# A change to a kernel

A Trainium2 kernel in raw Bass. Each change is traced through the code before it is run; then its result is given, and at the end why.

## The inputs

The reference program's inputs, by name, type and shape:

~~~text
x: float32 [64, 64, 256]
cond_1024: float32 [64, 256]
L0_cond_Wx: float32 [256, 1024]
L0_cond_Wh: float32 [256, 1024]
L0_cond_b: float32 [1024]
L0_ffn_w_gate: float32 [768, 256]
L0_ffn_w_up: float32 [768, 256]
L0_ffn_w_down: float32 [256, 768]
L1_cond_Wx: float32 [256, 256]
L1_cond_Wh: float32 [256, 256]
L1_cond_b: float32 [256]
L1_ffn_router_w: float32 [256, 8]
L1_ffn_router_b: float32 [8]
L1_ffn_sw1: float32 [256, 512]
L1_ffn_sb1: float32 [512]
L1_ffn_sw2: float32 [512, 256]
L1_ffn_sb2: float32 [256]
L1_ffn_rw1: float32 [8, 256, 512]
L1_ffn_rb1: float32 [8, 512]
L1_ffn_rw2: float32 [8, 512, 256]
L1_ffn_rb2: float32 [8, 256]
~~~

## The kernel

This version passes the check below. Parts that the changes do not touch are left out, as marked.

~~~python
from contextlib import ExitStack
import concourse.bass as bass
from concourse import mybir
ALU = mybir.AluOpType
ACT = mybir.ActivationFunctionType
AX = mybir.AxisListType
F32 = mybir.dt.float32
F16 = mybir.dt.float16
I16 = mybir.dt.int16
U16 = mybir.dt.uint16
I32 = mybir.dt.int32
U32 = mybir.dt.uint32
ds = bass.ds
P = 128
N = 64
T = 64
D = 256
KD = D // P
SC = KD * N
TILES = T // 2
GATES = 4 * D
# ... lines 22 to 24 left out
HT = H1 // P
E = 8
SLOTS = E + 1
SUPERS = 8
SUPER_T = T // SUPERS
CH = 4
PAIRS = TILES // 2
NEXT = ((0, 1), (2, 3), (4,), (5,))
RNN_FROM = 5
UP_LEAD = 3
RNN_SLOTS = 3
EARLY = (PAIRS - RNN_FROM) * RNN_SLOTS
LAG = 3
# ... lines 38 to 44 stand in the diff
BLOCKS = CH * IT
WBLK = 32
PIECES = 3 * I0 // P
QMAX = 32767.0
TINY = 1e-12
WS = 256.0
BIAS_SLOTS0 = GATES // P
BIAS_SLOTS1 = D // P
GATE_ORDER = [2, 3, 0, 1, 6, 7, 4, 5]
XRING = 4
AHEAD = XRING - 1
STEPS = 2 * XRING
# ... lines 57 to 65 left out
HALVES = 2
UROWS = HALVES * P
UNITS = T * N * TOP_K // UROWS + E - 1
DUMMY = E - 1
ROW = 2 * D + 2 * (SLOTS + 1)
W_AT = D
DST_AT = D + SLOTS
RING = 4
TURNS = -(-UNITS // RING)
LAST = UNITS - RING * (TURNS - 1)
NOWHERE = 1.0e6
K_DST, K_LANE, K_BASE, K_UNIT = 0, TILES, TILES + HALVES, TILES + HALVES + E
K_TRASH = K_UNIT + UNITS
K_ORDER = K_TRASH + RING * HALVES
K_COLS = K_ORDER + E
def mixed_layers(nc, a, rows_dram, out):
    with ExitStack() as ctx:
        def sb(name, shape, dt):
            return ctx.enter_context(nc.sbuf_tensor(name, shape, dt))
        def sem(name):
            return ctx.enter_context(nc.semaphore(name))
        ps = ctx.enter_context(nc.psum_tensor("ps", [P, 8, 512], F32))
        big = sb("big", [P, BLOCKS * BLOCK], F32)
        big16 = big[:, :].bitcast(F16)
        xn = sb("xn", [P, TILES, D], F32)
# ... lines 91 to 95 left out
        wt_h = sb("wt_h", [P, PIECES, D], F16)
        wt_l = sb("wt_l", [P, PIECES, D], F16)
        rx_h = sb("rx_h", [P, KD * D], F16)
        rx_l = sb("rx_l", [P, KD * D], F16)
        rh_h = sb("rh_h", [P, KD * D], F16)
        rh_l = sb("rh_l", [P, KD * D], F16)
# ... lines 102 to 116 left out
        b1_n = sb("b1_n", [SLOTS * HT, P], F32)
        b1_t = sb("b1_t", [P, SLOTS * HT], F32)
        b2_raw = sb("b2_raw", [3 * SLOTS, D], F32)
        b2_x = sb("b2_x", [3 * SLOTS, D], F16)
# ... lines 121 to 126 left out
        before = sb("before", [P, E, E], F32)
# ... lines 128 to 135 left out
        cond_n = tmp[0:N, 0:D]
# ... lines 137 to 141 left out
        b2_hi = cstate[0:3 * SLOTS, 0:D // 2].bitcast(F16)
# ... lines 143 to 148 left out
        wn = part(4096, PIECES * D).rearrange("p (q c) -> p q c", c=D)
        wx_raw = part(8704, 2048)
        wh_raw = part(10752, 2048)
# ... lines 152 to 177 left out
        def h1(part_, ht):
            at = H1_AT + part_ * 2048 + ht * 512
# ... lines 180 to 193 left out
        tail32 = spare[:, 1424:1424 + RING * HALVES * (SLOTS + 1)].rearrange("p (u h c) -> p u h c", u=RING, h=HALVES)
        xtail = spare[:, 1424:1424 + RING * HALVES * (SLOTS + 1)].bitcast(F16).rearrange("p (u h c) -> p u h c", u=RING, h=HALVES)
        tiles_i = spare[:, 144:144 + E].bitcast(I32)
        fill_i = spare[:, 152:152 + HALVES * E].bitcast(U32)
        dst_i = spare[:, 176:176 + HALVES * RING].bitcast(U32)
# ... lines 199 to 201 left out
        UNIT_AT = H1_AT + 2 * HT * 512
        xrt = [big16[:, UNIT_AT + u * XT:UNIT_AT + (u + 1) * XT] for u in range(RING)]
        H = HT * UROWS
        H1R_AT = UNIT_AT + RING * XT
        h1r = [big16[:, H1R_AT + 2 * u * H:H1R_AT + 2 * (u + 1) * H] for u in range(2)]
        w9t = [big16[0:3 * SLOTS, H1R_AT + c * 512:H1R_AT + (c + 1) * 512] for c in range(SUPERS)]
        hfr = [tmp[:, 2048 + u * H:2048 + (u + 1) * H] for u in range(2)]
        yr = [tmp[:, u * HALVES * D:(u + 1) * HALVES * D] for u in range(RING)]
        reached = spare[:, 640:640 + UNITS * E].rearrange("p (i e) -> p i e", e=E)
        square = spare[:, 1504:1568].rearrange("p (e j) -> p e j", j=E)
        d_cond, d_wx, d_wh, d_b, d_rnn, d_moe_small, d_base = (
            sem(s) for s in ("d_cond", "d_wx", "d_wh", "d_b", "d_rnn", "d_moe_small", "d_base"))
        d_stage = [sem(f"d_stage{i}") for i in range(2)]
        d_x2 = [sem(f"d_x2_{i}") for i in range(4)]
        d_ffn = [sem(f"d_ffn{i}") for i in range(3)]
        d_x = [sem(f"d_x{i}") for i in range(len(X_CHUNKS) - 1)]
# ... lines 218 to 223 stand in the diff
        f_done, ig_done, o_done = sem("f_done"), sem("ig_done"), sem("o_done")
        f_tanh, ig_tanh, o_tanh, c_tanh = sem("f_tanh"), sem("ig_tanh"), sem("o_tanh"), sem("c_tanh")
        fc_done, ig_prod, c_done, hs_done, hmax_done = (
            sem(s) for s in ("fc_done", "ig_prod", "c_done", "hs_done", "hmax_done"))
        x_high, x_low, x_used = sem("x_high"), sem("x_low"), sem("x_used")
        bias_ps, bias_kept, fig_preset, o_preset = (
            sem(s) for s in ("bias_ps", "bias_kept", "fig_preset", "o_preset"))
        x_turned = [sem(f"x_turned{i}") for i in range(XRING)]
        wq_step = sem("wq_step")
        w_tr, wt_hi_done, wt_lo_done = sem("w_tr"), sem("wt_hi_done"), sem("wt_lo_done")
        m_col, m_row, m_top, m_all, m_step = (sem(s) for s in ("m_col", "m_row", "m_top", "m_all", "m_step"))
# ... lines 235 to 251 left out
        table, result_go = sem("table"), sem("result_go")
        u_load = [sem(f"u_load{i}") for i in range(RING)]
        u_turned = [sem(f"u_turned{i}") for i in range(RING)]
        u_out = [sem(f"u_out{i}") for i in range(RING)]
        u_up, u_gelu, u_hi, u_lo, u_down, u_y, u_dst = (
            sem(s) for s in ("u_up", "u_gelu", "u_hi", "u_lo", "u_down", "u_y", "u_dst"))
# ... lines 258 to 269 left out
        TABLE_STEPS = 11 + 16 + HALVES
# ... lines 271 to 286 left out
        def w0_parts():
            for hi, lo, raw, scale in ((wx_h, wx_l, wx_raw, WS), (wh_h, wh_l, wh_raw, WS / 2)):
                hv, lv, rv = (v.rearrange("p (k c) -> p k c", k=KD) for v in (hi, lo, raw))
                for c0, c1, f in ((0, 3 * D, 0.5), (3 * D, 4 * D, 1.0)):
                    yield hv[:, :, c0:c1], lv[:, :, c0:c1], rv[:, :, c0:c1], scale * f
        x_dram = a["x"]
        out_rows = out[0:T * N, :].rearrange("(n j tt) d -> tt n j d", tt=2, n=N)
        block = ctx.enter_context(nc.Block())
        @block.sync
        def _(sp):
            sp.dma_start(cond_n[:, :], a["cond_1024"]).then_inc(d_cond, 16)
            def load_x(i):
                j0, j1 = X_CHUNKS[i:i + 2]
                for tt in range(2):
# ... lines 301 to 307 stand in the diff
                sp.wait_ge(x_low, j + 1)
                if j >= XRING:
                    sp.wait_ge(x_used, j - XRING + 1)
# ... lines 311 to 319 stand in the diff
            load_x(3)
            sp.dma_start(wn[:, 0:IT, :], a["L0_ffn_w_gate"].rearrange("(q p) c -> p q c", p=P)).then_inc(d_ffn[0], 16)
            turn_x(4)
            for j in range(5, 12):
                turn_x(j)
            load_x(4)
            turn_x(12)
            sp.dma_start(wn[:, IT:2 * IT, :], a["L0_ffn_w_up"].rearrange("(q p) c -> p q c", p=P)).then_inc(d_ffn[1], 16)
            turn_x(13)
            sp.dma_start(wn[:, 2 * IT:3 * IT, :].rearrange("p (o s) c -> p o (s c)", o=KD),
                         a["L0_ffn_w_down"].rearrange("(o p) c -> p o c", p=P)).then_inc(d_ffn[2], 16)
            for j in range(14, TILES):
                turn_x(j)
            for dst, name in ((rx_raw, "L1_cond_Wx"), (rh_raw, "L1_cond_Wh")):
                sp.dma_start(dst.rearrange("p (k c) -> p k c", k=KD),
                             a[name].rearrange("(k p) c -> p k c", p=P)).then_inc(d_rnn, 16)
            sp.dma_start(wr_raw[:, :].rearrange("p (k c) -> p k c", k=KD),
                         a["L1_ffn_router_w"].rearrange("(k p) c -> p k c", p=P)).then_inc(d_rnn, 16)
            sp.dma_start(rb_all[:, :], a["L1_ffn_router_b"].rearrange("(a e) -> a e", a=1).broadcast_to([P, E])).then_inc(d_rnn, 16)
            sp.dma_start(consts[:, :], a["consts"]).then_inc(d_const, 16)
            sp.dma_start(b1_n[0:E * HT, :], a["L1_ffn_rb1"].rearrange("e (h c) -> (e h) c", c=P)).then_inc(d_moe_small, 16)
            sp.dma_start(b1_n[E * HT:SLOTS * HT, :], a["L1_ffn_sb1"].rearrange("(h c) -> h c", c=P)).then_inc(d_moe_small, 16)
            for g in range(0, 3 * SLOTS, SLOTS):
                sp.dma_start(b2_raw[g:g + E, :], a["L1_ffn_rb2"]).then_inc(d_moe_small, 16)
                sp.dma_start(b2_raw[g + E:g + SLOTS, :], a["L1_ffn_sb2"].rearrange("(a c) -> a c", a=1)
# ... lines 345 to 347 left out
            def store_base(s):
                sp.wait_ge(added, 2 * s + 3)
                for tt in range(2):
                    sp.dma_start(out_rows[tt, :, 4 * s:4 * s + 4, :],
                                 xn[tt * N:(tt + 1) * N, 4 * s:4 * s + 4, :]).then_inc(d_base, 16)
            def load_part(i):
# ... lines 354 to 358 left out
                if i >= 2:
                    sp.wait_ge(e_lo, i - 1)
                sp.dma_start(stage[i % 2].rearrange("p (k c) -> p k c", k=HT if m else KD), src).then_inc(d_stage[i % 2], 16)
            for n in range(PAIRS):
                if n == RNN_FROM:
                    for early_ in (2, 3):
                        sp.wait_ge(d_x2[early_], 32)
                if n >= RNN_FROM - 1 and n - RNN_FROM + 1 < EARLY_PARTS:
                    load_part(n - RNN_FROM + 1)
                sp.wait_ge(x2_lo, n + 1)
                for dst, src in ((xh_t, x2h[x2_slot(n)]), (xl_t, x2l[x2_slot(n)])):
                    sp.dma_start_transpose(dst[:, 2 * n:2 * n + 2, :, :].rearrange("p j k c -> p (j k) c"),
# ... lines 371 to 373 left out
            for s in range(4):
                store_base(s)
            sp.wait_ge(table, TABLE_STEPS)
            sp.wait_ge(d_dummy, 16)
            for s in range(SUPERS):
                sp.wait_ge(d_rows[s], 128)
            def load(i, u):
                tile = sp.value_load(unit_i[0:1, 1, ds(i, 1)], min_val=0, max_val=E * REGION // UROWS + DUMMY - 1)
                sp.dma_start_transpose(xrt[u].bitcast(I16).rearrange("p (q r) -> p q r", r=UROWS),
                                       rows_dram.rearrange("(a r) c -> a r c", r=UROWS)[
                                           ds(tile, 1), :, 0:2 * D].rearrange("a r c -> (a r) c")).then_inc(u_turned[u], 16)
                sp.dma_start(xtail[:, u, :, :].bitcast(I16),
                             rows_dram.rearrange("(a h p) c -> p a h c", h=HALVES, p=P)[
                                 :, ds(tile, 1), :, 2 * D:ROW].rearrange("p a h c -> p (a h) c")).then_inc(u_load[u], 16)
            def refill(g, u):
                sp.wait_ge(u_dst, RING * g + u - RING + 1)
                load(RING * g + u, u)
            for e in range(E):
                sp.wait_ge(d_fill[e], 16 * HALVES)
            for i in range(E):
                if i < RING:
                    load(i, i)
                else:
                    refill(i // RING, i % RING)
                if i == RING - 1:
                    for s in range(4, SUPERS):
                        store_base(s)
            with sp.Fori(E // RING, TURNS - 1) as g:
                for u in range(RING):
                    refill(g, u)
            for u in range(LAST):
                refill(TURNS - 1, u)
            for u in range(RING):
                sp.wait_ge(u_out[u], OUT0 + 16 * HALVES * (TURNS if u < LAST else TURNS - 1))
        @block.gpsimd
        def _(pool):
            n = 0
            def step(ins):
                nonlocal n
                n += 1
                ins.then_inc(const_step, 1)
# ... lines 415 to 434 left out
            pool.dma_start(rows_dram.rearrange("(a p) c -> p a c", p=P)[:, E * REGION // P:, :],
                           empty.bitcast(I16).unsqueeze(1).broadcast_to([P, DUMMY * HALVES, ROW])).then_inc(d_dummy, 16)
            def to_rows(src, index, done):
                pool.indirect_dma_start(rows_dram[:, :], bass.IndirectOffsetOnAxis(index, 0), src, None,
                                        bounds_check=E * REGION - 1, oob_is_err=False).then_inc(done, 16)
            def superchunk_rows(s, between=None):
                b, first = s // 2, 4 * (s % 2)
# ... lines 442 to 444 left out
                for tt in range(first, first + 4):
                    for j in range(TOP_K):
                        to_rows(rows[:, tt, :].bitcast(I16), row_j[:, b % 2, tt, j:j + 1], d_rows[s])
                    if tt == first + 2 and between is not None:
                        pool.wait_ge(filled, HALVES)
                        fill(between)
            def fill(e):
                for h in range(HALVES):
                    to_rows(empty.bitcast(I16), fill_i[:, h * E + e:h * E + e + 1], d_fill[e])
            for s in range(SUPERS - 1):
                superchunk_rows(s)
            superchunk_rows(SUPERS - 1, 0)
            for e in range(1, E):
                fill(e)
# ... lines 459 to 472 stand in the diff
                                                oob_is_err=True, compute_op=ALU.add).then_inc(u_out[u], 16)
            for u in range(RING):
                pool.dma_start(out[T * N + u * UROWS:T * N + (u + 1) * UROWS, :].rearrange("(h p) d -> p h d", p=P),
                               empty32[:, 0:D].unsqueeze(1).broadcast_to([P, HALVES, D])).then_inc(u_out[u], OUT0)
            pool.wait_ge(table, TABLE_STEPS)
            pool.wait_ge(d_base, 16 * 2 * SUPERS)
            with pool.Fori(0, TURNS - 1) as g:
                results(g, RING)
            results(TURNS - 1, LAST)
        @block.tensor
        def _(pe):
            pe.wait_ge(const_step, 3)
            pe.wait_ge(d_cond, 16)
            for k in range(KD):
                mm = pe.transpose(ps[:, 6, k * N:(k + 1) * N], cond_n[:, k * P:(k + 1) * P], ident[0:N, 0:N])
            mm.then_inc(cond_t, 1)
# ... lines 489 to 491 left out
            def biases(par):
                for bank, s0, s1 in ((0, 0, 2), (2, 2, 6), (4, 6, 8)):
                    mm = pe.matmul(ps[:, bank + par, 0:(s1 - s0) * P], brow0, sel0[:, s0 * P:s1 * P], start=True, stop=False,
                                   skip_group_check=True)
                mm.then_inc(bias_ps, 1)
            def x_part(slot, par, half):
                for s in range(4 * half, 4 * half + 4):
                    g = GATE_ORDER[s]
                    for k in range(KD):
                        cols = slice(k * GATES + g * P, k * GATES + (g + 1) * P)
                        for w, h in ((wx_h, 0), (wx_l, 0), (wx_h, 1)):
                            mm = pe.matmul(gate_ps(par, s), w[:, cols], xt[:, slot, h, k, :], start=False, stop=False,
                                           skip_group_check=True)
                if half:
                    mm.then_inc(x_used, 1)
            def h_part(t, u, par):
                def products(pairs, low):
                    for s, k in pairs:
                        g = GATE_ORDER[s]
                        cols = slice(k * GATES + g * P, k * GATES + (g + 1) * P)
                        for w in ((wh_h,) if low else (wh_h, wh_l)):
                            mm = pe.matmul(gate_ps(par, s)[:, u * N:(u + 1) * N], w[:, cols], hb[:, u, low, k * N:(k + 1) * N],
                                           start=False, stop=low == 1, skip_group_check=True)
                    return mm
# ... lines 516 to 525 left out
            def lstm_turn(i, pieces, last):
                for r in range(STEPS):
# ... lines 528 to 535 left out
                    for n, w in enumerate(pieces):
# ... lines 537 to 539 left out
                        for c in range(4):
                            mm = pe.transpose(ps[:, 6, c * P:(c + 1) * P], wd[:, c * P:(c + 1) * P], ident[:, :])
                        mm.then_inc(w_tr, 1)
# ... lines 543 to 550 left out
            x_part(0, 0, 1)
            pe.wait_ge(prep_v, PREP0)
            lstm_turn(0, (), False)
            with pe.Fori(1, 1 + LATE) as i:
                lstm_turn(i, (i - 1,), False)
            lstm_turn(6, (LATE, LATE + 1), False)
            lstm_turn(7, (LATE + 2, LATE + 3), True)
            def spread(n):
                pe.wait_ge(m_col, n + 1)
                pe.transpose(ps[0:1, 7, 0:P], colmax[:, n:n + 1], ident[:, :]).then_inc(m_row, 1)
                pe.wait_ge(m_top, n + 1)
                pe.matmul(ps[:, 7, 256 + n:257 + n], ones_row[:, :], top[:, n:n + 1],
# ... lines 563 to 569 stand in the diff
                        if first and it < 3 and before_ is not None:
                            pe.wait_ge(before_, BLOCKS + 1 + it)
# ... lines 572 to 577 stand in the diff
                                for w, x in ((wt_h, 0), (wt_l, 0), (wt_h, 1)):
                                    mm = pe.matmul(o, w[:, piece, k * P:(k + 1) * P], r[x][:, k, :, :],
                                                   start=n == 0, stop=n == 5)
                                    n += 1
                        mm.then_inc(pair_done, 1)
                        if first and it == spread_after:
                            for m in maxima:
                                spread(m)
                chunk(0, True)
                with pe.Fori(1, CH) as cc:
                    chunk(cc, False)
            spread(0)
            pe.wait_ge(wt_lo_done, PIECES // 2)
            ffn_pass(0, (pair_free_a, 0), chunk_ready=xq_lo)
# ... lines 592 to 594 left out
            def down_products(cc, j, it):
                pieces = slice(2 * IT + it // 2, 2 * IT + it // 2 + I0 // D + 1, I0 // D)
                cols = slice((it % 2) * P, (it % 2 + 1) * P)
                for h in range(2):
                    for w, x in ((wt_h, 0), (wt_l, 0), (wt_h, 1)):
                        at = (IT * cc + it) * 2 * BLOCK + x * BLOCK + (2 * j + h) * P
                        mm = pe.matmul(ps[:, j, h * D:(h + 1) * D], big16[:, ds(at, P)], w[:, pieces, cols],
                                       start=it == 0 and h == 0 and w is wt_h and x == 0,
                                       stop=it == IT - 1 and x == 1, skip_group_check=True)
                return mm
            def rnn_x(t):
# ... lines 606 to 609 left out
                pe.matmul(ps[:, 4 + t % 2, 0:SC], brow1[:, :], sel1[:, :], start=True, stop=False, skip_group_check=True)
                for o in range(KD):
                    for k in range(KD):
                        cols = slice(k * D + o * P, k * D + (o + 1) * P)
                        for w, v in ((rx_h, xh_t), (rx_l, xh_t), (rx_h, xl_t)):
                            pe.matmul(ps[:, 4 + t % 2, o * N:(o + 1) * N], w[:, cols],
                                      v[:, t // 2, k, t % 2 * N:(t % 2 + 1) * N], start=False, stop=False,
                                      skip_group_check=True)
            def rnn_h(t):
# ... lines 619 to 624 left out
                for low in (0, 1):
                    if low and t:
                        pe.wait_ge(r_lo, t)
                    for o in range(KD):
                        for k in range(KD):
                            cols = slice(k * D + o * P, k * D + (o + 1) * P)
                            for w in ((rh_h,) if low else (rh_h, rh_l)):
                                mm = pe.matmul(ps[:, 4 + t % 2, o * N:(o + 1) * N], w[:, cols], state(low, k),
                                               start=False, stop=low == 1, skip_group_check=True)
                mm.then_inc(r_sum, 1)
# ... lines 635 to 641 left out
            pe.transpose(ps[:, 6, 0:SLOTS * HT], b1_n[:, :], ident[0:SLOTS * HT, 0:SLOTS * HT]).then_inc(b1_tr, 1)
            for it in range(IT):
                pe.wait_ge(o_lo, it + 1)
                for j in range(4):
                    mm = down_products(0, j, it)
                    if it == IT - 1:
                        mm.then_inc(down, 1)
            for n in range(4, PAIRS):
# ... lines 650 to 652 left out
                for it in range(IT):
                    if n % 4 == 0:
                        pe.wait_ge(o_lo, IT * (n // 4) + it + 1)
                    mm = down_products(n // 4, n % 4, it)
                    if it == IT - 1:
                        mm.then_inc(down, 1)
                    if n >= RNN_FROM and it % 2:
                        rnn_step((n - RNN_FROM) * RNN_SLOTS + it // 2)
            def hidden_up(m):
                c, ht = m // 4, m % 4
                use = up_use(m)
                if ht == 0:
# ... lines 665 to 668 left out
                for k in range(KD):
                    for low, v in ((0, xh_t), (1, xh_t), (0, xl_t)):
                        at = E * EXP + low * 1024 + k * H1 + ht * P
                        mm = pe.matmul(ps[:, use % 3, :], big16[:, at:at + P], v[:, 4 * c:4 * c + 4, k, :],
                                       start=n == 0, stop=n == 5)
                        n += 1
                mm.then_inc(up1, 1)
            def hidden_down(m):
                c, ht = m // 4, m % 4
                pe.wait_ge(split_lo, 2 + m + 1)
                if ht == 0:
                    pe.wait_ge(added, 2 * c + 1)
                for tt in range(4):
                    for hp, wp in ((0, 0), (0, 1), (1, 0)):
                        at = E * EXP + 2048 + wp * 1024 + ht * D
                        pe.matmul(ps[:, 3 + tt // 2 * 3, (tt % 2) * D:(tt % 2 + 1) * D],
                                  h1(hp, ht)[:, tt * P:(tt + 1) * P], big16[:, at:at + D],
                                  start=ht == 0 and hp == 0 and wp == 0 and tt % 2 == 0, stop=False,
                                  skip_group_check=True)
                if ht == 3:
                    pe.wait_ge(bank_free, weight_use(c // 2) + 1)
                    for b in range(2):
                        for tt in (2 * b, 2 * b + 1):
                            mm = pe.matmul(ps[:, 3 + b * 3, (tt % 2) * D:(tt % 2 + 1) * D], w9t[c][:, tt * P:(tt + 1) * P],
                                           b2_x[:, :], start=False, stop=True, skip_group_check=True)
                        mm.then_inc(down1, 1)
            def router(b):
# ... lines 696 to 698 left out
                for tt in range(BT):
                    n = 0
                    for k in range(KD):
                        for parts, v in ((2, xh_t), (1, xl_t)):
                            mm = pe.matmul(ps[:, 7, 2 * tt * E:(2 * tt + parts) * E], v[:, BT * b + tt, k, :],
                                           wr[:, k, 0:parts, :], start=n == 0 and tt == 0, stop=n == 3,
                                           skip_group_check=True)
                            n += 1
                mm.then_inc(route, 1)
            def places(b):
                pe.wait_ge(route_c, b + 1)
                pe.matmul(ps[:, 7, PLACE_AT:PLACE_AT + BT * E], tri16[:, :], chosen[:, :, :], start=True, stop=False,
                          skip_group_check=True)
                for back in range(1, BT + 1):
                    mm = pe.matmul(ps[:, 7, PLACE_AT + back * E:PLACE_AT + (BT + 1) * E], ones16[:, :],
                                   chosen[:, 0:BT + 1 - back, :], start=False, stop=back == BT, skip_group_check=True)
                mm.then_inc(placed_sum, 1)
            def row_turn(s, b):
# ... lines 717 to 719 left out
                for t2 in range(2):
                    for part_, v in enumerate((xh_t, xl_t)):
                        for k in range(KD):
                            at = t2 * 512 + part_ * D + k * P
                            mm = pe.transpose(ps[:, use % 3, :].bitcast(F16)[:, at:at + P], v[:, 4 * s + 2 * b + t2, k, :],
                                              ident16[:, :])
                mm.then_inc(row_ps, 1)
            def weight_turn(b):
# ... lines 728 to 731 left out
                for tt in range(BT):
                    mm = pe.transpose(ps[0:3 * SLOTS, use % 3, :].bitcast(F16)[:, tt * P:(tt + 1) * P], w9x[:, tt, :],
                                      ident16[:, :])
                mm.then_inc(w9_tr, 1)
            pe.wait_ge(x2_new, PAIRS - 3)
            pe.wait_ge(b1_ready, 1)
            pe.wait_ge(e_lo, PARTS.index((E, 1)) + 1)
            for m in range(STAGES + LAG):
                t = EARLY + 2 * m
                if m == 1:
                    pe.wait_ge(x2_new, PAIRS)
                if m < STAGES:
                    hidden_up(m)
                if t < T:
# ... lines 746 to 751 stand in the diff
                    row_turn(2 * b, 0)
                    row_turn(2 * b, 1)
                if m in SECOND_AT:
# ... lines 755 to 762 stand in the diff
                    weight_turn(SECOND_AT.index(m))
            pe.wait_ge(e_lo, 2 * SLOTS)
            pe.wait_ge(table, TABLE_STEPS)
            pe.wait_ge(bank_free, STAGES + 5 * SUPERS // 2)
            pe.wait_ge(added, 2 * SUPERS + 1)
            def expert(i):
                return pe.value_load(unit_i[0:1, 0, ds(i, 1)], min_val=0, max_val=E)
            def unit_up(i, g, u, e):
                pe.wait_ge(u_turned[u], 16 * g + 16)
                for ht in range(HT):
                    if ht % 2 == 0 and not (isinstance(i, int) and i < 2):
                        pe.wait_ge(u_gelu, 2 * i - 3 + ht // 2)
                    n = 0
                    for k in range(KD):
                        for low, x in ((0, 0), (1, 0), (0, 1)):
                            at = (x * KD + k) * UROWS
                            mm = pe.matmul(ps[:, 2 * (u % 2) + ht // 2, (ht % 2) * UROWS:(ht % 2 + 1) * UROWS],
                                           big16[:, ds(e * EXP + low * 1024 + k * H1 + ht * P, P)],
                                           xrt[u][:, at:at + UROWS], start=n == 0 and ht % 2 == 0, stop=n == 5,
                                           skip_group_check=True)
                            n += 1
                    if ht % 2:
                        mm.then_inc(u_up, 1)
            def unit_down(i, u, e):
                pe.wait_ge(u_lo, 2 * i + 2)
# ... lines 788 to 802 stand in the diff
                count = LAST if last else RING
                for u in range(count):
                    i = RING * g + u
                    if not (last and u + 1 >= count):
                        then = expert(i + 1)
                        unit_up(i + 1, g + (u + 1) // RING, (u + 1) % RING, then)
                    unit_down(i, u, now)
                    now = then
            units(0, False)
            with pe.Fori(1, TURNS - 1) as g:
                units(g, False)
            units(TURNS - 1, True)
        @block.scalar
        def _(act):
            b0 = a["L0_cond_b"].rearrange("(g c) -> g c", c=P)
            b1 = a["L1_cond_b"].rearrange("(g c) -> g c", c=P)
            for half in range(2):
                at = half * BIAS_SLOTS0
# ... lines 821 to 824 left out
                at = half * BIAS_SLOTS1
                act.dma_start(braw1[at:at + BIAS_SLOTS1, :], b1).then_inc(d_b, 16)
            act.sem_inc(pair_free_a, 3)
# ... lines 828 to 841 left out
            def x_up(j, slot, turn):
                if not (isinstance(turn, int) and turn == 0):
                    act.wait_ge(x_turned[slot], 16 * turn)
                act.activation(xs[:, slot, 0, :], xn[:, ds(j, 1), :].rearrange("p a c -> p (a c)"), ACT.Copy).then_inc(x_high, 1)
            def preset(par, bank, s0, s1, done):
                act.activation(ps[:, bank + par, 0:(s1 - s0) * P], bias_rows[:, s0 * P:s1 * P], ACT.Copy).then_inc(done, 1)
            def lstm_turn(i, pieces, last=False):
                for r in range(STEPS):
# ... lines 850 to 858 left out
                    for n, w in enumerate(pieces):
# ... lines 860 to 862 left out
                        act.activation(wt_h[:, ds(2 * w, 2), :], ps[:, 6, :].rearrange("p (q c) -> p q c", q=2), ACT.Copy,
# ... lines 864 to 867 left out
            act.wait_ge(d_wx, 16)
            for i, (hi, lo, raw, scale) in enumerate(w0_parts()):
                if i == 2:
                    act.wait_ge(d_wh, 16)
# ... lines 872 to 876 left out
            act.sem_inc(fig_preset, 1)
# ... lines 878 to 897 left out
            def blk(p):
                return big[:, ds(p * BLOCK, BLOCK)]
# ... lines 900 to 936 left out
            def o_integers(p, it, first):
                if not first:
# ... lines 939 to 961 left out
            act.activation(b1_t[:, :], ps[:, 6, 0:SLOTS * HT], ACT.Copy).then_inc(b1_ready, 1)
# ... lines 963 to 978 left out
            def gelu_pass(m, low):
                c, ht = m // 4, m % 4
# ... lines 981 to 983 left out
                ins = act.activation((hf[m % 2], h1(0, ht))[low], ps[:, up_use(m) % 3, :], ACT.Gelu, scale=1 / WS,
                                     bias=b1_t[:, HT * E + ht:HT * E + ht + 1])
                if low:
                    ins.then_inc(bank_free, 1)
            def rows_out(s, b):
# ... lines 989 to 991 left out
                first = 4 * (s % 2) + 2 * b
                act.activation(rows[:, first:first + 2, 0:2 * D],
# ... lines 994 to 998 left out
            def weights_out(b):
                act.wait_ge(w9_tr, b + 1)
                for c in (2 * b, 2 * b + 1):
                    ins = act.activation(w9t[c], ps[0:3 * SLOTS, weight_use(b) % 3, :].bitcast(F16)[:, c % 2 * 512:c % 2 * 512 + 512],
                                         ACT.Copy)
                ins.then_inc(bank_free, 1)
            for m in range(STAGES + LAG):
# ... lines 1006 to 1029 left out
            def unit_gelu(i, u):
                e = act.value_load(unit_i[0:1, 0, ds(i, 1)], min_val=0, max_val=E)
                for b in range(2):
# ... lines 1033 to 1035 left out
                    for ht in (2 * b, 2 * b + 1):
                        ins = act.activation(hfr[u % 2][:, ht * UROWS:(ht + 1) * UROWS],
                                             ps[:, 2 * (u % 2) + b, (ht % 2) * UROWS:(ht % 2 + 1) * UROWS], ACT.Gelu,
                                             scale=1 / WS, bias=b1_t[:, ds(HT * e + ht, 1)])
                    ins.then_inc(u_gelu, 1)
            unit_gelu(0, 0)
            def units(g, last):
                count = LAST if last else RING
                for u in range(count):
                    i = RING * g + u
                    if not (last and u + 1 >= count):
                        unit_gelu(i + 1, (u + 1) % RING)
# ... lines 1048 to 1052 left out
        def _(dve):
            dve.sem_inc(pair_free_v, 3)
            dve.sem_inc(prod, 2)
            dve.sem_inc(split_lo, 2)
            dve.sem_inc(added, 1)
            n_prep = 0
            def prep(ins):
                nonlocal n_prep
                n_prep += 1
                ins.then_inc(prep_v, 1)
# ... lines 1063 to 1086 left out
            def x_down(j, slot):
                dve.wait_ge(x_high, j + 1)
                dve.tensor_tensor(xs[:, slot, 1, :], xn[:, ds(j, 1), :].rearrange("p a c -> p (a c)"), xs[:, slot, 0, :],
# ... lines 1090 to 1103 left out
            for i, (hi, lo, raw, scale) in enumerate(w0_parts()):
# ... lines 1105 to 1109 left out
            def lstm_step(t, u, pair):
# ... lines 1111 to 1122 left out
                hi, h = hb[:, 1 - u, 0, :], hs[:, ds(t * SC, SC)]
# ... lines 1124 to 1130 left out
                if u:
                    dve.tensor_reduce(maxes[:, 0, ds(pair, 1)], hs[:, ds((t - 1) * SC, 2 * SC)], AX.X, ALU.max,
                                      apply_absolute_value=True).then_inc(hmax_done, 1)
            def lstm_turn(i, pieces, last=False):
                s16, i16 = blk_s[:, 0, :], blk_s[:, 1, :]
                for r in range(STEPS + 1):
# ... lines 1137 to 1141 left out
                    for n, w in enumerate(pieces):
                        raw = wn[:, ds(2 * w, 2), :].rearrange("p q (b c) -> p (q b) c", c=WBLK)
# ... lines 1144 to 1160 left out
                        if r == at[5]:
                            dve.wait_ge(wt_hi_done, w + 1)
                            dve.scalar_tensor_tensor(out=wt_l[:, ds(2 * w, 2), :],
                                                     in0=ps[:, 6, :].rearrange("p (q c) -> p q c", q=2), scalar=WS,
                                                     in1=wt_h[:, ds(2 * w, 2), :], op0=ALU.mult,
# ... lines 1166 to 1188 left out
            def mstep(ins):
                nonlocal n_step
                n_step += 1
                ins.then_inc(m_step, 1)
# ... lines 1193 to 1223 left out
            def blk(p):
                return big[:, ds(p * BLOCK, BLOCK)]
            def abs_max(out_, in_):
                return dve.tensor_reduce(out_, in_, AX.X, ALU.max, apply_absolute_value=True)
            with dve.Fori(0, CH) as cc:
                for it in range(IT):
                    dve.wait_ge(pair_free_a, 3 + IT * cc + it + 1)
                    abs_max(maxes[:, 1, ds(IT * cc + it, 1)], blk(IT * cc + it)).then_inc(gate_max, 1)
# ... lines 1232 to 1272 left out
            with dve.Fori(0, CH) as cc:
                for it in range(IT):
# ... lines 1275 to 1280 left out
                    abs_max(maxes[:, 1, ds(p, 1)], blk(p)).then_inc(prod_max, 1)
# ... lines 1282 to 1289 left out
            def o_split(p, it):
                dve.wait_ge(o_int, p + 1)
                hi = big16[:, ds(p * 2 * BLOCK, BLOCK)]
                lo = big16[:, ds(p * 2 * BLOCK + BLOCK, BLOCK)]
# ... lines 1294 to 1342 left out
            def link(ins):
                nonlocal n_route
                n_route += 1
                ins.then_inc(route_step, 1)
# ... lines 1347 to 1414 left out
            def row(ins):
                nonlocal n_table
                n_table += 1
                ins.then_inc(table, 1)
                dve.wait_ge(table, n_table)
            cnt, till, lim, over, first, end = (count[:, i, :] for i in range(6))
            unit = consts[:, K_UNIT:K_UNIT + UNITS]
            def table_fills():
# ... lines 1423 to 1425 left out
                row(dve.tensor_copy(first, tiles_i[:, :]))
                row(dve.tensor_scalar(till, first, 1.0, None, ALU.max))
                row(dve.scalar_tensor_tensor(out=lim, in0=till, scalar=float(UROWS), in1=cnt, op0=ALU.mult, op1=ALU.subtract))
                for h in range(HALVES):
# ... lines 1430 to 1434 left out
            def table_ends():
                row(dve.scalar_tensor_tensor(out=key, in0=consts[:, K_ORDER:K_ORDER + E], scalar=-1 / 16, in1=till,
                                             op0=ALU.mult, op1=ALU.add))
                row(dve.tensor_tensor(square, key.unsqueeze(1).broadcast_to([P, E, E]),
                                      key.unsqueeze(2).broadcast_to([P, E, E]), ALU.is_lt))
                row(dve.tensor_tensor(square, square, till.unsqueeze(1).broadcast_to([P, E, E]), ALU.mult))
                row(dve.tensor_reduce(first, square, AX.X, ALU.add))
                row(dve.tensor_tensor(end, first, till, ALU.add))
            def table_experts():
                row(dve.tensor_reduce(lead, till, AX.X, ALU.add))
                row(dve.tensor_scalar(lead, lead, -1.0, float(UNITS), ALU.mult, ALU.add))
                row(dve.tensor_scalar(turned, unit, lead, float(UNITS), ALU.is_lt, ALU.mult))
                row(dve.scalar_tensor_tensor(out=turned, in0=turned, scalar=lead, in1=unit, op0=ALU.subtract, op1=ALU.add))
                row(dve.tensor_tensor(reached, turned.unsqueeze(2).broadcast_to([P, UNITS, E]),
# ... lines 1449 to 1462 stand in the diff
                                             op0=ALU.add, op1=ALU.mult))
                row(dve.scalar_tensor_tensor(out=unit_f[:, 0, :], in0=unit_f[:, 0, :], scalar=REGION / UROWS, in1=turned,
                                             op0=ALU.mult, op1=ALU.add))
                row(dve.tensor_tensor(unit_i[:, 1, :], unit_f[:, 0, :], unit_f[:, 1, :], ALU.subtract))
                assert n_table == TABLE_STEPS, n_table
            for m in range(STAGES + LAG):
                t = EARLY + 2 * m
                if t < T:
                    rnn_low(t)
                if m in BATCH_AT:
                    logits(BATCH_AT.index(m))
# ... lines 1474 to 1478 left out
                    rnn_low(t + 1)
                if m in BATCH_AT:
                    top_two(BATCH_AT.index(m))
                if m - 1 in BATCH_AT:
                    places(BATCH_AT.index(m - 1))
                if m in SECOND_AT:
                    tails(2 * SECOND_AT.index(m) + 1)
                if m == TABLE_AT[0]:
                    table_fills()
                if m == TABLE_AT[1]:
                    table_ends()
# ... lines 1490 to 1495 stand in the diff
                if m in FILL_AT:
                    part_low(EARLY_PARTS + FILL_AT.index(m))
            def unit_split(i, u):
                for b in range(2):
                    n = 2 * i + b
                    cols = slice(b * 2 * UROWS, (b + 1) * 2 * UROWS)
                    dve.wait_ge(u_gelu, n + 1)
                    if b == 0 and not (isinstance(i, int) and i < 2):
                        dve.wait_ge(u_down, i - 1)
                    hi, lo = h1r[u % 2][:, 0:H][:, cols], h1r[u % 2][:, H:2 * H][:, cols]
                    dve.tensor_copy(hi, hfr[u % 2][:, cols]).then_inc(u_hi, 1)
                    dve.wait_ge(u_hi, n + 1)
# ... lines 1508 to 1524 stand in the diff
                for u in range(count):
                    i = RING * g + u
                    if not (last and u + 1 >= count):
                        unit_split(i + 1, (u + 1) % RING)
                    unit_result(i, g, u)
            units(0, False)
            with dve.Fori(1, TURNS - 1) as g:
                units(g, False)
            units(TURNS - 1, True)
_INS = ['x', 'cond_1024', 'L0_cond_Wx', 'L0_cond_Wh', 'L0_cond_b', 'L0_ffn_w_gate', 'L0_ffn_w_up', 'L0_ffn_w_down',
        'L1_cond_Wx', 'L1_cond_Wh', 'L1_cond_b', 'L1_ffn_router_w', 'L1_ffn_router_b', 'L1_ffn_sw1', 'L1_ffn_sb1',
        'L1_ffn_sw2', 'L1_ffn_sb2', 'L1_ffn_rw1', 'L1_ffn_rb1', 'L1_ffn_rw2', 'L1_ffn_rb2']
def kernel(**inputs):
# ... lines 1538 to 1550 left out
    k[:, K_LANE:K_LANE + HALVES] = lanes[:, None] + P * _np.arange(HALVES)
# ... lines 1552 to 1554 left out
    k[:, K_TRASH:K_ORDER] = T * N + lanes[:, None] + P * _np.arange(RING * HALVES)
# ... lines 1556 to 1558 left out
    out = nc.dram_tensor("out_0", (T * N + RING * UROWS, D), F32, kind="ExternalOutput").ap()
    mixed_layers(nc, args, rows, out)
    r = _run(nc, [arrays], core_ids=[0])
    return r.results[0]["out_0"][0:T * N].reshape(N, T, D)
~~~

## The check

Each version is built for the chip and then run in the instruction-level simulator with its race detector on. The run must end, and the outputs must be finite and agree with the reference within bounds. A version can fail by a data race, a semaphore race, a deadlock, NaN or inf, wrong values, a read of memory that it has not written, or a refusal by the build. The simulator fills memory that was never written with NaN and refuses most reads of bytes that still belong to an earlier tile. The race detector takes semaphore waits and drains, with what follows from them, as order. Queue order serves between TensorE's matmuls and transposes, except in the row-tile case below; on another engine it does not order a compute instruction's write after an earlier compute instruction's read, whatever the distance. It also counts as data races, when nothing orders them, two engines on one PSUM bank and 32-partition quadrant, reads included; two matmuls from different row tiles of one tiling mode into one bank and quadrant; and two Pool instructions in which different Q7 cores both read or both write the same 16 partitions, the cores being counted from each operand's start partition. A wait on an engine's compute instruction covers its earlier compute instructions. Most reads of SBUF or PSUM bytes last written under another tensor's name are refused, padding included.

## Change 1, to the kernel above

~~~diff
--- before.py
+++ after.py
@@ -38,7 +38,7 @@
 STAGES = 4 * SUPERS
 BATCH_AT = (0, 4, 9, 16)
 SECOND_AT = (2, 7, 11, 18)
-TABLE_AT = (18, 19, 20, 21)
+TABLE_AT = (18, 19, 21, 22, 23)
 BT = 8
 PLACE_AT = 128
 BLOCK = 1024
@@ -218,6 +218,7 @@
         const_step = sem("const_step")
         cond_t = sem("cond_t")
         prep_v = sem("prep_v")
+        u_half, u_down_a = sem("u_half"), sem("u_down_a")
         h_hi = sem("h_hi")
         h_lo = sem("h_lo")
         w0_hi = sem("w0_hi")
@@ -301,7 +302,7 @@
                     sp.dma_start(xn[tt * N:(tt + 1) * N, j0:j1, :],
                                  x_dram.rearrange("n (j tt) d -> tt n j d", tt=2)[tt, :, j0:j1, :]).then_inc(d_x[i], 16)
             load_x(0)
-            for dst, name, done in ((wx_raw, "L0_cond_Wx", d_wx), (wh_raw, "L0_cond_Wh", d_wh)):
+            def load_gates(dst, name, done):
                 sp.dma_start(dst.rearrange("p (k c) -> p k c", k=KD),
                              a[name].rearrange("(k p) c -> p k c", p=P)).then_inc(done, 16)
             def turn_x(j):
@@ -311,9 +312,11 @@
                 sp.dma_start_transpose(xt[:, j % XRING, :, :, :].rearrange("p h k c -> p (h k) c"),
                                        xs[:, j % XRING, :, :].rearrange("p h d -> p (h d)")
                                        ).then_inc(x_turned[j % XRING], 16)
-            load_x(1)
+            load_gates(wx_raw, "L0_cond_Wx", d_wx)
             turn_x(0)
             turn_x(1)
+            load_gates(wh_raw, "L0_cond_Wh", d_wh)
+            load_x(1)
             load_x(2)
             turn_x(2)
             turn_x(3)
@@ -459,14 +462,14 @@
             def results(g, count):
                 for u in range(count):
                     i = RING * g + u
-                    pool.wait_ge(u_y, i + 1)
-                    pool.wait_ge(u_dst, i + 1)
                     first = pool.value_load(unit_i[0:1, 2, ds(i, 1)], min_val=0, max_val=UNITS)
                     for s in range(RING):
                         pool.wait_ge(u_out[s], (first + (RING - 1 - s)) // RING * (16 * HALVES) + OUT0)
-                    pool.sem_inc(result_go, 1)
+                    pool.wait_ge(u_dst, i + 1)
                     for h in range(HALVES):
                         at = HALVES * u + h
+                        pool.wait_ge(u_y if h else u_half, i + 1)
+                        pool.sem_inc(result_go, 1)
                         pool.indirect_dma_start(out[:, :], bass.IndirectOffsetOnAxis(dst_i[:, at:at + 1], 0),
                                                 yr[u][:, h * D:(h + 1) * D], None,
                                                 bounds_check=T * N + RING * UROWS - 1,
@@ -563,7 +566,7 @@
                           start=True, stop=True).then_inc(m_all, 1)
             def ffn_pass(first_piece, free, before_=None, maxima=(), chunk_ready=None, spread_after=2):
                 def chunk(cc, first):
-                    if chunk_ready is not None:
+                    if chunk_ready is not None and not first:
                         pe.wait_ge(chunk_ready, 2 * cc + 2)
                     for it in range(IT):
                         pe.wait_ge(free[0], free[1] + 1 + IT * cc + it)
@@ -572,6 +575,8 @@
                         piece = first_piece + it
                         for half in range(2):
                             o = ps[:, 2 * (it % 3) + half, :]
+                            if chunk_ready is not None and first and it == 0:
+                                pe.wait_ge(chunk_ready, half + 1)
                             r = [v[:, :, ds(16 * cc + 8 * half, 8), :] for v in (xh_v, xl_v)]
                             n = 0
                             for k in range(KD):
@@ -746,6 +751,8 @@
                     rnn_step(t)
                 if m in BATCH_AT:
                     router(BATCH_AT.index(m))
+                if m >= LAG:
+                    hidden_down(m - LAG)
                 if m - 1 in BATCH_AT:
                     b = BATCH_AT.index(m - 1)
                     places(b)
@@ -755,8 +762,6 @@
                     b = SECOND_AT.index(m)
                     row_turn(2 * b + 1, 0)
                     row_turn(2 * b + 1, 1)
-                if m >= LAG:
-                    hidden_down(m - LAG)
                 if t + 1 < T:
                     rnn_step(t + 1)
                 if m in SECOND_AT:
@@ -788,15 +793,15 @@
                 if not (isinstance(i, int) and i < 2):
                     pe.wait_ge(u_y, i - 1)
                 n = 0
-                for ht in range(HT):
-                    for hp, wp in ((0, 0), (0, 1), (1, 0)):
-                        for h in range(HALVES):
+                for h, done in enumerate((u_down_a, u_down)):
+                    for ht in range(HT):
+                        for hp, wp in ((0, 0), (0, 1), (1, 0)):
                             at = hp * H + ht * UROWS + h * P
-                            mm = pe.matmul(ps[:, 6 + u % 2, h * D:(h + 1) * D], h1r[u % 2][:, at:at + P],
+                            mm = pe.matmul(ps[:, 4 + 2 * (u % 2) + h, 0:D], h1r[u % 2][:, at:at + P],
                                            big16[:, ds(e * EXP + 2048 + wp * 1024 + ht * D, D)],
-                                           start=n == 0, stop=n >= 11 * HALVES, skip_group_check=True)
+                                           start=n % 12 == 0, stop=n % 12 == 11, skip_group_check=True)
                             n += 1
-                mm.then_inc(u_down, 1)
+                    mm.then_inc(done, 1)
             unit_up(0, 0, 0, expert(0))
             def units(g, last):
                 now = expert(RING * g)
@@ -1449,14 +1454,15 @@
                                       end.unsqueeze(1).broadcast_to([P, UNITS, E]), ALU.is_ge))
                 row(dve.tensor_tensor(begun, turned.unsqueeze(2).broadcast_to([P, UNITS, E]),
                                       first.unsqueeze(1).broadcast_to([P, UNITS, E]), ALU.is_ge))
+            def table_which():
                 row(dve.tensor_tensor(begun, begun, reached, ALU.subtract))
                 row(dve.tensor_tensor(begun, begun, consts[:, K_ORDER:K_ORDER + E].unsqueeze(1).broadcast_to([P, UNITS, E]),
                                       ALU.mult))
                 row(dve.tensor_reduce(unit_f[:, 0, :], begun, AX.X, ALU.add))
                 row(dve.tensor_scalar(unit_f[:, 0, :], unit_f[:, 0, :], -1.0, float(E), ALU.mult, ALU.add))
+            def table_units():
                 row(dve.tensor_tensor(reached, reached, till.unsqueeze(1).broadcast_to([P, UNITS, E]), ALU.mult))
                 row(dve.tensor_reduce(unit_f[:, 1, :], reached, AX.X, ALU.add))
-            def table_units():
                 row(dve.tensor_copy(unit_i[:, 0, :], unit_f[:, 0, :]))
                 row(dve.tensor_scalar(real, unit_f[:, 0, :], float(E), None, ALU.is_lt))
                 row(dve.scalar_tensor_tensor(out=unit_i[:, 2, :], in0=unit_f[:, 1, :], scalar=lead, in1=real,
@@ -1490,6 +1496,8 @@
                 if m == TABLE_AT[2]:
                     table_experts()
                 if m == TABLE_AT[3]:
+                    table_which()
+                if m == TABLE_AT[4]:
                     table_units()
                 if m >= LAG and (m - LAG) % 4 == 3:
                     add_shared((m - LAG) // 4)
@@ -1508,17 +1516,16 @@
                     dve.tensor_tensor(lo, hfr[u % 2][:, cols], hi, ALU.subtract).then_inc(u_lo, 1)
             def unit_result(i, g, u):
                 e = dve.value_load(unit_i[0:1, 0, ds(i, 1)], min_val=0, max_val=E)
-                dve.wait_ge(u_down, i + 1)
                 dve.wait_ge(u_load[u], 16 * g + 16)
                 if not (isinstance(g, int) and g == 0):
                     dve.wait_ge(u_out[u], 16 * HALVES * g + OUT0)
-                for h in range(HALVES):
-                    ins = dve.tensor_scalar(yr[u][:, h * D:(h + 1) * D], ps[:, 6 + u % 2, h * D:(h + 1) * D],
-                                            tail32[:, u, h, ds(e, 1)], None, ALU.mult)
-                ins.then_inc(u_y, 1)
                 dve.tensor_tensor(dst_i[:, HALVES * u:HALVES * (u + 1)],
                                   tail32[:, u, :, SLOTS:SLOTS + 1].rearrange("p h a -> p (h a)"),
                                   consts[:, K_TRASH + HALVES * u:K_TRASH + HALVES * (u + 1)], ALU.min).then_inc(u_dst, 1)
+                for h, done, made in ((0, u_down_a, u_half), (1, u_down, u_y)):
+                    dve.wait_ge(done, i + 1)
+                    dve.tensor_scalar(yr[u][:, h * D:(h + 1) * D], ps[:, 4 + 2 * (u % 2) + h, 0:D],
+                                      tail32[:, u, h, ds(e, 1)], None, ALU.mult).then_inc(made, 1)
             unit_split(0, 0)
             def units(g, last):
                 count = LAST if last else RING
~~~

### Trace

1. Hunks in order.
- TABLE_AT grows to five entries.
- Semaphores u_half and u_down_a are new.
- The gate loads become `load_gates`, and load_x(1) moves behind turn_x(0), turn_x(1) and the wh load.
- Pool `results` waits u_dst later, then u_half or u_y per half, with two increments of result_go per unit.
- `ffn_pass` waits chunk_ready per half in its first chunk.
- `hidden_down(m - LAG)` moves ahead of places and row_turn.
- `unit_down` runs h outermost, into banks 4 + 2*(u%2) + h, signalling u_down_a then u_down.
- The table code is split into table_which and table_units.
- `unit_result` issues the dst_i instruction (u_dst) first, then waits for each half and scales it.

2. Table. The moved `row(...)` calls keep their number: experts, which and units still run in that order at m = 21, 22, 23, and STAGES + LAG = 35, so all are reached. TABLE_STEPS is unchanged, and each `row` waits on itself. Every consumer waits on `table` at the full count. This closes.

3. Sync prologue. turn_x(1) waits x_low >= 2 before load_x(1) and the wh load are issued. Does chunk 0 hold j = 0 and 1, and do x_up(0) and x_up(1) precede `act.wait_ge(d_wh, 16)`? X_CHUNKS and the deciding ScalarE and VectorE lines are left out, so no deadlock can be shown from the print.

4. `ffn_pass`, first chunk: half 0 of it = 0 waits xq_lo >= 1, half 1 waits >= 2, and later chunks wait 2*cc + 2. Half h reads `ds(16 * cc + 8 * half, 8)`. One increment per eight-step half agrees with the old total of two per chunk; the producer is left out. Later `it` values follow the waits in PE order.

5. `hidden_down` moved. At m = 7 it handles stage 4 and waits added >= 3. At m = 6 hidden_down(3), with ht = 3, has posted down1, and DVE's `add_shared(0)` stands at the end of its m = 6. weight_turn(0) at m = 2 comes before hidden_down(3) at m = 6; for c = 2 weight_turn(1) at m = 7 comes before m = 14; for c = 4 m = 11 comes before m = 22; for c = 6 m = 18 comes before m = 30. No cycle appears in the printed lines; the place of split_lo's producer is left out.

6. `unit_down` banks. u even gives 4 and 5, u odd gives 6 and 7; unit_up uses 0 to 3. Each half has 4*3 = 12 matmuls: n = 0 and 12 start, n = 11 and 23 stop. Each group now owns its bank, so no start clears the other's bits. Width is 256 fp32, within a bank. Reuse: `pe.wait_ge(u_y, i - 1)` covers unit i-2, and u_y is posted by the h = 1 read, which follows the h = 0 read on DVE; a wait on an engine's compute instruction covers its earlier compute instructions. While DVE reads bank 4, PE writes bank 5, which is another bank. Banks 4 and 5 last held the RNN sums. PE waits for bank_free at its total and `added` before the units, and those stand behind the RNN work on ScalarE. No conflict is seen.

7. h1r reuse. DVE's split of i+2 waits u_down >= i+1 at b = 0, posted on the last matmul of both halves. hi and lo of unit i are therefore fully read. Closed.

8. Pool. For h = 0 it waits u_half >= i+1, for h = 1 u_y >= i+1, and u_dst >= i+1 before both. The source yr[u] half and the dst_i columns are complete at each issue. DVE rewrites yr[u] and dst_i for unit i+4 after `dve.wait_ge(u_out[u], 16 * HALVES * g + OUT0)`. For g = 1 that is 32 + OUT0, both DMAs of unit u plus the fill. The moved dst_i write stays behind that wait. Closed.

9. Who else waits on u_dst? Sync's `refill`, which is unchanged: `sp.wait_ge(u_dst, RING * g + u - RING + 1)` and then `load(RING * g + u, u)`. For unit 4, g = 1 and u = 0, so it waits u_dst >= 1. The load writes xrt[0] by transpose and all of `xtail[:, u, :, :]`, the same bytes that tail32 views as F32.

10. Is xrt[0] free then? unit_result(0) follows unit_split(1) on DVE. That split has waited u_gelu for unit 1, hence u_up for unit 1, and PE's unit_up(0) is older. xrt[0] is free.

11. Is xtail[0] free then? In the old order, both tensor_scalar reads of `tail32[:, u, h, ds(e, 1)]` preceded the dst_i instruction, so u_dst >= 1 covered all readers. In the new order for i = 0, DVE waits u_load[0] >= 16, issues dst_i with u_dst += 1, waits u_down_a >= 1, reads tail32[:, 0, 0, e], waits u_down >= 1, and reads tail32[:, 0, 1, e]. The increment says nothing about those two later reads.

12. Can something else hold sync back? Before refill of unit 4 it waits d_fill, which Pool posts with no tie to unit 0's result, and the store_base(4..7) waits on `added`, which belongs to the earlier phase. `load` itself contains only a value_load and the two DMAs. No u_y, u_half or u_out wait is in `refill`; sync's u_out waits stand at the end. The load transpose does not order the following xtail DMA either: the Trainium skill's DMA page says that DMAs on one queue are not ordered by it, and that only completion semaphores order them.

13. Middle trip, i = 9, u = 1, g = 2: sync's load of unit 13 waits u_dst >= 10, posted before the reads of tail32[:, 1, ...] for unit 9. The same gap exists at every unit with a successor four later. The final four have no refill. So the xtail write by DMA and the DVE scalar read lack order from the first refill onward. If the DMA lands first, unit i's rows are scaled by another unit's weights, but the missing order comes first.

14. Weighing. The deciding lines are all printed: `refill`'s wait on u_dst, the xtail write, and the tail32 reads now behind the u_dst increment. This is independent of timing for a detector that follows semaphore order. Wrong values are a possible consequence, and a prologue deadlock rests on unseen lines only. The forecast is a data race on xtail/tail32 between sync's refill DMA and VectorE's scaling of the output halves.

Verdict before the run: it fails with a data race (chance of passing: 4 in 100).

### Result

The version failed with a data race.

~~~text
RaceCondition: Single-core race (core 0)
WRITE(wt_l) without proper synchronization with prior op READ(wt_l) which is DVE instruction #1125, but this WRITE is only synchronized with DVE instructions through #1124. The current op is SDMA packets on HWDGE queue of SP (qSPDynamicHW) engines 0,1,2,3,4,5,6,7,8,9,10,11,12,13,14,15 (#136 on engine 0).
Prior Instruction I-14873 : DVE TensorScalarPtr out=[dt.float32@tmp_set:[[4096, 128], [1, 256]]] in=[dt.float32@ps_set+2048:[[4096, 128], [1, 256]], dt.float32@wt_l_set:R[DVE_tmp_14878][[2304, 128], [1, 1]]] op0=AluOpType.mult reverse0=False op1=AluOpType.bypass reverse1=False apply_transpose=False is_tensor_scalar_addr=False is_scalar_tensor_tensor=False is_tensor_tensor_scan=False negate_second_output=False  update:S[u_half]++1
Current Instruction I-394 :  SP DMACopy out=[dt.int16@wt_l_set+3872:[[4608, 128], [20, 2], [1, 20]], R64[SP_bcreg0_lo:SP_bcreg0_hi]] in=[dt.int16@rows_set:R[SP_tmp_392][[532, 128], [68096, 2], [1, 20]], R64[SP_bcreg0_lo:SP_bcreg0_hi]] queue=qSPDynamicHW mode=Copy oob_is_err=True cce_op=AluOpType.bypass single_packet=False ant_dge_precooked=True  update:S[u_load0]+=16
~~~

## Trying a fix

Step 11 found this fault. DVE #1125, I-14873, is the h = 0 scaling (`ps` offset 2048 is bank 4, update u_half); the refill's I-394, two runs of 20, posts u_load0. The wait reaches only #1124, the u_dst instruction. `refill` must wait for u_y, after both reads.

~~~diff
--- before.py
+++ after.py
@@ -390,5 +390,5 @@
                                  :, ds(tile, 1), :, 2 * D:ROW].rearrange("p a h c -> p (a h) c")).then_inc(u_load[u], 16)
             def refill(g, u):
-                sp.wait_ge(u_dst, RING * g + u - RING + 1)
+                sp.wait_ge(u_y, RING * g + u - RING + 1)
                 load(RING * g + u, u)
             for e in range(E):
~~~

u_y rises once per unit, on the h = 1 scaling, which follows the dst_i instruction and the h = 0 scaling on VectorE, so one wait covers all three reads of tail32. The count is unchanged. Unit i's result needs loads only up to unit i + 1, while the refill loads i + 4, so no cycle closes. The remaining risk is a fault in unprinted lines or later in the unit loop that this race hid. Chance of passing: 91 in 100.

The patched version passed the check.

The run confirms that waiting for `u_y` closes the race, and no second fault appeared; the patched version was not run on a chip. It cures the fault and keeps every hunk. It gives up only the refill's start ahead of the scalings, which the kernel before the change did not have either. That #1124 is the `u_dst` instruction is a reading of the printed order; the message gives only its number. No hunk was run alone.

## Why change 1 failed

The check's rule decides: a wait on an engine's compute instruction covers its earlier compute instructions, not its later ones. Before the change both scalings preceded the `dst_i` instruction on VectorE, so the wait for `u_dst` in `refill` covered them. The change turned that order round and left the wait as it was.

On a chip the hazard is real too. After `u_dst`, DVE can still be waiting for `u_down_a` and `u_down` while SP issues the copy. The skill's DMA page says that semaphore waits happen on the issuing sequencer before dispatch, so nothing else holds the DMA back. An early landing would scale rows by another unit's weights (not run).

The trace in hindsight. Steps 9 and 11 decided it. The recount of steps 9 and 13 holds: unit 4 waits for 1, unit 13 waits for 10, and the last four units have no refill. Steps 3, 4 and 5 rested partly on left-out lines (the prologue order, the producer of `xq_lo`, the place of `split_lo`'s producer), and step 6 on left-out RNN lines for banks 4 and 5. The failing message alone does not settle them; the patched version keeps all those hunks, so the check accepts them together. The trace named wrong values only as a consequence and established no second fault.

To carry over. When a semaphore's incrementing instruction is moved ahead of reads or writes on the same engine, list every waiter of that semaphore, unchanged ones on other queues included, and check whether what each waiter then overwrites or reads is still to be read or written by the instructions that now come later.
